# A change to a kernel

A Trainium2 kernel in Tile. Each change is traced through the code before it is run; then its result is given, and at the end why.

## The inputs

From the reference program:

~~~python
kernel_name = 'mk_macaron_d2_jaxref_r8_8c9dd1'
~~~

The reference program's inputs, by name, type and shape:

~~~text
L0_attn_x: float32 [4, 512, 128]
L0_attn_W_qkv: float32 [128, 3072]
L0_attn_RF: float32 [16, 64, 64]
L0_attn_W_out: float32 [1024, 128]
L0_attn_b_out: float32 [128]
L0_ffn_w_gate: float32 [16, 128]
L0_ffn_w1_e: float32 [16, 64, 128]
L0_ffn_w3_e: float32 [16, 64, 128]
L0_ffn_w2_e: float32 [16, 128, 64]
L0_ffn_w1_s: float32 [128, 128]
L0_ffn_w3_s: float32 [128, 128]
L0_ffn_w2_s: float32 [128, 128]
L1_attn_w_qkv: float32 [128, 3072]
L1_attn_w_o: float32 [1024, 128]
L1_attn_log_p: float32 [16, 1, 1]
L1_attn_log_a: float32 [16, 1, 1]
L1_attn_w1: float32 [32, 32]
L1_attn_b1: float32 [32]
L1_attn_w2: float32 [32, 16]
L1_attn_b2: float32 [16]
L1_ffn_Wg: float32 [128, 512]
L1_ffn_bg: float32 [512]
L1_ffn_Wu: float32 [128, 512]
L1_ffn_bu: float32 [512]
L1_ffn_Wd: float32 [512, 128]
L1_ffn_bd: float32 [128]
L1_ffn_Wq: float32 [128, 512]
L1_ffn_keys: float32 [4, 64, 2, 64]
L1_ffn_down_embed: float32 [512, 128]
L1_ffn_up_embed: float32 [512, 128]
~~~

## The kernel

This version passes the check below. Parts that the changes do not touch are left out, as marked.

~~~python
from contextlib import ExitStack
import numpy as np
import concourse.bass as bass
import concourse.tile as tile
from concourse import mybir
from concourse._compat import with_exitstack
from concourse.masks import make_identity
FP = mybir.dt.float32
AF = mybir.ActivationFunctionType
ALU = mybir.AluOpType
AX = mybir.AxisListType
PSUM = bass.MemoryType.PSUM
DRAM = bass.MemoryType.DRAM
P = 128
NB, SEQ, DIM = 4, 512, 128
NT = NB * SEQ // P
BT = SEQ // P
H, DH = 16, 64
NHP = H // 2
EPS_LN = 1e-5
NE, FE = 16, 64
NG = 4
NCH = NE * FE // P
PH, NK, TK, NX = 4, 64, 8, 512
NXC = NX // P
NEAR, NFAR = TK * NK, TK * TK
ALL = NEAR + NFAR
GQ = 8
XTOP = SEQ - GQ
RW = 640
KW = XTOP + P
GW = XTOP + 20
TW = XTOP + 72
ORDERED = {getattr(mybir.EngineType, e) for e in ("PE", "DVE", "Activation", "Pool")}
MASKED = -1.0e30
LOWEST = -3.0e38
TAKEN = -2.9e38
def bc(ap, axis, n):
    shape = list(ap.shape)
    shape.insert(axis, n)
    return ap.unsqueeze(axis).to_broadcast(shape)
def rows(q):
    a = q % 4 * 2 * H + q // 4
    return slice(a, a + 2 * H - 1, 2)
class Route:
    def __init__(u, net, i, sb, ps, tag, spare=False):
        u.net, u.nc, u.i, u.sb, u.ps, u.tag, u.spare = net, net.nc, i, sb, ps, tag, spare
    def best(u):
        nc, sb = u.nc, u.sb
        u.top8 = sb.tile([P, 2, PH, TK], FP, tag="best", name="best")
        for h in range(PH):
            nc.vector.max(u.top8[:, 1, h, :], u.sim[:, 1, h, :])
            nc.vector.max(u.top8[:, 0, h, :], u.sim[:, 0, h, TK:])
    def near(u):
        nc, sb = u.nc, u.sb
        u.al = sb.tile([P, PH, NEAR + 2 * NFAR], FP, tag="al", name="al")
        for h in range(PH):
            nc.gpsimd.tensor_tensor(
                u.al[:, h, :NEAR].rearrange("p (i j) -> p i j", j=NK),
                bc(u.sim[:, 0, h, :TK], 2, NK),
                bc(u.sim[:, 1, h], 1, TK),
                ALU.add,
            )
    def far(u):
        nc = u.nc
        for k, x in enumerate((u.top8[:, 0], u.sim[:, 0, :, :TK])):
            at = NEAR + k * NFAR
            nc.gpsimd.tensor_tensor(
                u.al[:, :, at : at + NFAR].rearrange("p h (i j) -> p h i j", j=TK),
                bc(x, 3, TK),
                bc(u.top8[:, 1], 2, TK),
                ALU.add,
            )
    def tops(u, *heads):
        if not heads[0]:
            u.top = u.sb.tile([P, PH, TK], FP, tag="top", name="top")
        for h in heads:
            u.nc.vector.max(u.top[:, h, :], u.al[:, h, NEAR:])
        if heads[-1] == PH - 1:
            u.least = u.sb.tile([P, PH], FP, tag="least", name="least")
            u.nc.vector.tensor_scalar(u.least, u.top[:, :, 0], -1.0, None, ALU.mult)
    def replace(u, *heads):
        if not heads[0]:
            u.rep = u.sb.tile([P, PH, ALL], FP, tag="rep", name="rep", bufs=1 if u.spare else 2)
        for h in heads:
            u.nc.vector.match_replace(
                u.rep[:, h, :], u.top[:, h, :], u.al[:, h, :ALL], LOWEST
            )
    def take(u, half):
        for h in (2 * half, 2 * half + 1):
            u.tops(h)
            u.replace(h)
    def norm8(u):
        nc, sb = u.nc, u.sb
        ex = sb.tile([P, PH, TK], FP, tag="ex", name="ex")
        u.z = sb.tile([P, PH], FP, tag="z", name="z")
        for h in range(PH):
            nc.scalar.activation(
                ex[:, h, :],
                u.top[:, h, :],
                AF.Exp,
                bias=u.least[:, h : h + 1],
                accum_out=u.z[:, h : h + 1],
            )
        nc.scalar.activation(u.z, u.z, AF.Ln)
    def shift(u):
        nc = u.nc
        nc.vector.tensor_tensor(u.z, u.least, u.z, ALU.subtract)
    def exps(u):
        nc = u.nc
        if u.spare:
            u.wt = u.al[:, :, :ALL]
        else:
            u.wt = u.sb.tile([P, PH, ALL], FP, tag="wt", name="wt")
        for h in range(PH):
            nc.scalar.activation(
                u.wt[:, h, :], u.al[:, h, :ALL], AF.Exp, bias=u.z[:, h : h + 1]
            )
    def select(u):
        u.nc.vector.scalar_tensor_tensor(u.wt, u.rep, TAKEN, u.wt, ALU.is_lt, ALU.mult)
    def heads(u):
        nc, sb = u.nc, u.sb
        nc.gpsimd.tensor_tensor(u.wt[:, 0:2], u.wt[:, 0:2], u.wt[:, 2:4], ALU.add)
        u.ws = sb.tile([P, ALL + 1], FP, tag="ws", name="ws", bufs=1 if u.spare else 2)
        nc.gpsimd.tensor_tensor(u.ws[:, :ALL], u.wt[:, 0], u.wt[:, 1], ALU.add)
        x = u.net.xs[u.i]
        nc.gpsimd.tensor_tensor(x, x, u.net.bd, ALU.add)
    def last(u):
        nc = u.nc
        ws = u.ws
        nc.vector.tensor_reduce(
            ws[:, ALL : ALL + 1], ws[:, NEAR - 1 : ALL], AX.X, ALU.add
        )
        nc.vector.tensor_copy(ws[:, NEAR - 1 : NEAR], ws[:, ALL : ALL + 1])
    def turn(u):
        nc, ps = u.nc, u.ps
        u.pw = ps.tile([P, NXC, P], FP, tag=u.tag, name="pw")
        for c in range(NXC):
            nc.tensor.transpose(u.pw[:, c, :], u.ws[:, c * P : (c + 1) * P], u.net.ident)
        u.po = ps.tile([P, DIM], FP, tag=u.tag, name="po")
# ... lines 141 to 148 left out
    def weigh(u):
        nc, sb = u.nc, u.sb
        u.cT = sb.tile([P, NXC, P], FP, tag="cT", name="cT", bufs=1 if u.spare else 2)
        nc.vector.tensor_tensor(u.cT, u.pw, u.sP, ALU.mult)
    def finish(u):
        nc = u.nc
        for c in range(NXC):
            nc.tensor.matmul(
                u.po, u.cT[:, c, :], u.net.up[:, c, :], start=False, stop=(c == NXC - 1)
            )
    def add(u):
        u.net.residual(u.i, u.po, 0.5)
class Net:
    def __init__(self, ctx, tc, t):
        self.tc, self.nc, self.t = tc, tc.nc, t
        nc = self.nc
        const = ctx.enter_context(tc.tile_pool(name="const", bufs=1, reuse_waits="tile"))
        self.const = const
        self.xs, self.pinned = [], False
        self.tokens()
        self.ident = const.tile([P, P], FP, tag="ident", name="ident")
        make_identity(nc, self.ident)
        self.nhalf = const.tile([P, BT], FP, tag="nhalf", name="nhalf")
        nc.vector.memset(self.nhalf, -0.5)
    def tokens(self):
        x_tok = self.t["x"].flatten_outer_dims()
        for i in range(NT):
            xi = self.const.tile([P, DIM], FP, tag=f"x{i}", name=f"x{i}")
            eng = self.nc.sync if i % 2 else self.nc.scalar
            eng.dma_start(xi, x_tok[i * P : (i + 1) * P, :])
            self.xs.append(xi)
    def load(self, pool, name, shape, src, eng=None):
        w = pool.tile(shape, FP, tag=name, name=name)
        ins = (eng or self.nc.sync).dma_start(w, src)
        if self.pinned:
            self.tc.keep_in_program_order(ins)
        return w
    def evac(self, k, out, in_):
        if k % 2:
            self.nc.vector.tensor_copy(out, in_)
        else:
            self.nc.scalar.copy(out, in_)
    def norm_T(self, blk, sb, ps, ps_tag, keep=None):
        return self.norm_T_apply(blk, sb, ps, ps_tag, self.norm_T_stats(blk, sb), keep)
    def norm_T_stats(self, blk, sb):
        nc = self.nc
        st = sb.tile([P, BT, 6], FP, tag="ln_st", name="ln_st")
        mv = sb.tile([P, BT, 2], FP, tag="ln_mv", name="ln_mv")
        for i in range(BT):
            nc.vector.bn_stats(st[:, i, :], self.xs[blk * BT + i])
            nc.vector.bn_aggr(mv[:, i, :], st[:, i, :])
        ve = sb.tile([P, BT], FP, tag="ln_ve", name="ln_ve")
        nc.gpsimd.tensor_scalar(ve, mv[:, :, 1], EPS_LN, None, ALU.add)
        rs = sb.tile([P, BT], FP, tag="ln_rs", name="ln_rs")
        nc.gpsimd.tensor_tensor(rs, ve, self.nhalf, ALU.pow)
        return mv, rs
    def norm_T_apply(self, blk, sb, ps, ps_tag, stats, keep=None, bufs=2):
        nc = self.nc
        mv, rs = stats
        pt = ps.tile([P, SEQ], FP, tag=ps_tag, name="ln_pt")
        for i in range(BT):
            if keep is None:
                xn = sb.tile([P, DIM], FP, tag="ln_xn", name="ln_xn")
# ... lines 212 to 217 left out
        xT = sb.tile([P, SEQ], FP, tag="ln_xT", name="ln_xT", bufs=bufs)
        nc.scalar.copy(xT, pt)
        return xT
    def norm_stats(self, i, sb):
        nc = self.nc
        st = sb.tile([P, 6], FP, tag="lt_st", name="lt_st")
        mv = sb.tile([P, 2], FP, tag="lt_mv", name="lt_mv")
        nc.vector.bn_stats(st, self.xs[i])
        nc.vector.bn_aggr(mv, st)
        rs = sb.tile([P, 1], FP, tag="lt_rs", name="lt_rs")
        nc.gpsimd.tensor_scalar(rs, mv[:, 1:2], EPS_LN, None, ALU.add)
        nc.gpsimd.tensor_tensor(rs, rs, self.nhalf[:, 0:1], ALU.pow)
        return mv, rs
    def norm_apply(self, i, sb, stats):
        mv, rs = stats
        xn = sb.tile([P, DIM], FP, tag="lt_xn", name="lt_xn")
        self.nc.vector.tensor_scalar(xn, self.xs[i], mv[:, 0:1], rs, ALU.subtract, ALU.mult)
        return xn
    def norm_turn(self, xn, sb, ps, tag="mm", bufs=2):
        pt = ps.tile([P, P], FP, tag=tag, name="lt_pt")
        self.nc.tensor.transpose(pt, xn, self.ident)
        xT = sb.tile([P, P], FP, tag="lt_xT", name="lt_xT", bufs=bufs)
        self.nc.scalar.copy(xT, pt)
        return xT
    def spread(self, sb, sd, parts):
        nc = self.nc
        d = sd.tile([NE, SEQ], FP, tag="rows", name="rows")
        for a, rows in parts:
            nc.sync.dma_start(d[rows, :], a)
        w = sb.tile([P, NE // 2, SEQ], FP, tag="spread", name="spread")
        for o in range(2):
            at = d[o::2, :]
            at = bass.AP(at.tensor, at.offset, [[0, DH], *at.ap])
            nc.sync.dma_start(w[o * DH : (o + 1) * DH], at)
        return w
    def residual(self, i, psum, scale):
        self.nc.vector.scalar_tensor_tensor(self.xs[i], psum, scale, self.xs[i], ALU.mult, ALU.add)
    def moe_weights(self, pool):
        t = self.t
        self.wg0 = self.load(pool, "wg0", [P, NE], t["w_gateT"])
        self.w1 = self.load(pool, "w1", [P, NE * FE + P], t["w1T"])
        self.w3 = self.load(pool, "w3", [P, NE * FE + P], t["w3T"], self.nc.scalar)
        self.w2 = self.load(
            pool, "w2", [P, NCH + 1, DIM], t["w2T"].rearrange("(c p) h -> p c h", p=P)
        )
        self.tri = self.load(pool, "tri", [P, NE, NE], t["tri"].partition_broadcast(P))
    def moe(self, between=None):
        nc, tc = self.nc, self.tc
        with (
            tc.tile_pool(name="m_sb", bufs=2, reuse_waits="tile") as sb,
            tc.tile_pool(name="m_d", bufs=2, space=DRAM) as sd,
            tc.tile_pool(name="m_ps", bufs=5, space=PSUM, reuse_waits="tile") as ps,
            tc.tile_pool(name="m_ps1", bufs=1, space=PSUM, reuse_waits="tile") as ps1,
            tc.tile_pool(name="m_po", bufs=2, space=PSUM, reuse_waits="tile") as pso,
        ):
            def gate(blk):
                xT = self.norm_T(blk, sb, ps, "mm")
                pl = ps1.tile([P, BT, NE], FP, tag="gate", name="pl")
# ... lines 276 to 279 left out
                s = sb.tile([P, BT, NE], FP, tag="s", name="s")
                nc.scalar.activation(s, pl, AF.Sigmoid)
                s4 = s.rearrange("p t (g k) -> p (t g) k", k=NE // NG)
                hi = sb.tile([P, BT * NG, 2], FP, tag="hi", name="hi")
                lo = sb.tile([P, BT * NG, 2], FP, tag="lo", name="lo")
                nc.vector.tensor_tensor(hi, s4[:, :, 0:4:2], s4[:, :, 1:4:2], ALU.max)
                nc.vector.tensor_tensor(lo, s4[:, :, 0:4:2], s4[:, :, 1:4:2], ALU.min)
                m1 = sb.tile([P, BT * NG], FP, tag="m1", name="m1")
                m2 = sb.tile([P, BT * NG], FP, tag="m2", name="m2")
                m3 = sb.tile([P, BT * NG], FP, tag="m3", name="m3")
# ... lines 290 to 293 left out
                gs = sb.tile([P, BT, NG], FP, tag="gs", name="gs")
                nc.vector.tensor_tensor(gs.rearrange("p t g -> p (t g)"), m1, m2, ALU.add)
                def rank(v, n, tag):
                    gt = sb.tile([P, BT, n, n], FP, tag=f"gt{tag}", name="gt", bufs=1)
                    eq = sb.tile([P, BT, n, n], FP, tag=f"eq{tag}", name="eq", bufs=1)
                    other, own = bc(v, 2, n), bc(v, 3, n)
                    tri = bc(self.tri[:, :n, :n], 1, BT)
                    nc.vector.tensor_tensor(eq, other, own, ALU.is_equal)
                    nc.gpsimd.tensor_tensor(eq, eq, tri, ALU.mult)
                    nc.vector.tensor_tensor(gt, other, own, ALU.is_gt)
                    nc.gpsimd.tensor_tensor(gt, gt, eq, ALU.add)
                    r = sb.tile([P, BT, n], FP, tag=f"rk{tag}", name="rk")
                    nc.vector.tensor_reduce(r, gt, AX.X, ALU.add)
                    return r
                ok = rank(gs, NG, "g")
                nc.vector.tensor_scalar(ok, ok, 1.5, None, ALU.is_lt)
                mk = sb.tile([P, BT, NE], FP, tag="mk", name="mk")
# ... lines 311 to 316 left out
                w = sb.tile([P, BT, NE], FP, tag="wsel", name="w")
# ... lines 318 to 325 left out
                ws = sb.tile([P, BT], FP, tag="ws", name="ws")
# ... lines 327 to 330 left out
                pc = ps1.tile([NE, SEQ], FP, tag="gate", name="pcT")
                for i in range(BT):
                    nc.tensor.transpose(pc[:, i * P : (i + 1) * P], w[:, i, :], self.ident)
                cT = sb.tile([NE, SEQ], FP, tag="cT", name="cT")
                nc.vector.tensor_copy(cT, pc)
                return xT, self.spread(sb, sd, [(cT, slice(0, NE))])
            def experts(blk, xT, cw):
                hT = sb.tile([P, NCH + 1, SEQ], FP, tag="hT", name="hT")
                for c in range(NCH + 1):
                    pg = ps.tile([P, SEQ], FP, tag="mm", name="pg")
                    nc.tensor.matmul(pg, self.w1[:, c * P : (c + 1) * P], xT, start=True, stop=True)
                    pu = ps.tile([P, SEQ], FP, tag="mm", name="pu")
                    nc.tensor.matmul(pu, self.w3[:, c * P : (c + 1) * P], xT, start=True, stop=True)
                    g = sb.tile([P, SEQ], FP, tag="g", name="g", bufs=4)
# ... lines 345 to 350 left out
                for i in range(BT):
                    po = pso.tile([P, DIM], FP, tag="po", name="po")
# ... lines 353 to 367 left out
    def linear_loads(self, pool):
        t = self.t
        self.wqkT = self.load(
            pool, "wqkT", [P, 2 * NHP, DIM], t["W_qkT"].rearrange("(c p) i -> p c i", p=P)
        )
        self.rf = self.load(pool, "rf", [P, NHP, DH], t["RFp"])
        self.wvT = self.load(pool, "wvT", [P, NHP, DIM], t["W_vT"].rearrange("(c p) i -> p c i", p=P))
        self.wout = self.load(
            pool, "wout", [P, NHP, DIM], t["W_out"].rearrange("(c p) o -> p c o", p=P)
        )
    def linear_fold(self, pool):
        nc, tc = self.nc, self.tc
        self.wf = wf = pool.tile([P, 2, H * DH], FP, tag="wf", name="wf")
        self.wvo = wvo = pool.tile([P, NHP, 2, DIM], FP, tag="wvo", name="wvo")
        self.bout = self.load(pool, "bout", [P, DIM], self.t["b_out"].partition_broadcast(P))
        self.tiny = pool.tile([P, 1], FP, tag="tiny", name="tiny")
        nc.vector.memset(self.tiny, 1e-6)
        with tc.tile_pool(name="af_ps", bufs=4, space=PSUM, reuse_waits="tile") as ps:
            for s in range(2):
                for odd in range(2):
                    r = slice(odd * DH, (odd + 1) * DH)
                    pf = ps.tile([P, NHP, DH], FP, tag="pf", name="pf")
# ... lines 390 to 399 left out
                    pw = ps.tile([P, NHP // 2, DIM], FP, tag="pf", name="pw")
# ... lines 401 to 406 left out
    def linear_attn(self):
        nc, tc, wf = self.nc, self.tc, self.wf
        with (
            tc.tile_pool(name="a_w", bufs=1, reuse_waits="tile") as wp,
            tc.tile_pool(name="a_sb", bufs=2, reuse_waits="tile") as sb,
            tc.tile_pool(name="a_d", bufs=2, space=DRAM) as sd,
            tc.tile_pool(name="a_ps", bufs=5, space=PSUM, reuse_waits="tile") as ps,
            tc.tile_pool(name="a_po", bufs=3, space=PSUM, reuse_waits="tile") as pso,
        ):
            kbs = []
            for j in range(2):
                kb = wp.tile([P, NHP, 32], FP, tag=f"kb{j}", name=f"kb{j}")
                nc.gpsimd.memset(kb, 0.0)
                kbs.append(kb)
            def features(b):
                xn = sb.tile([P, BT, DIM + 1], FP, tag="xn", name="xn")
# ... lines 423 to 427 left out
                phk = sb.tile([P, BT, H * DH], FP, tag="phk", name="phk", bufs=1)
                for i in range(BT):
                    for half in range(2):
                        cols = slice(half * SEQ, (half + 1) * SEQ)
                        pk = ps.tile([P, SEQ], FP, tag="mm", name="pk")
# ... lines 433 to 439 left out
                phq = sb.tile([P, NHP, SEQ], FP, tag="phq", name="phq")
                for c in range(NHP):
                    pq = ps.tile([P, SEQ], FP, tag="mm", name="pq")
# ... lines 443 to 447 left out
                U = sb.tile([P, NHP, DIM + 1], FP, tag="U", name="U")
                c0 = 0
                for k, n in enumerate((3, 3, 2)):
                    pu = pso.tile([P, n, DIM + 1], FP, tag="po", name="pu")
# ... lines 452 to 469 left out
                pd = pso.tile([P, SEQ], FP, tag="po", name="pd")
# ... lines 471 to 481 left out
                rd = sb.tile([P, SEQ], FP, tag="rd", name="rd")
# ... lines 483 to 490 left out
            def output(b, phq, U, rn):
                UT = sb.tile([P, NHP, P], FP, tag="UT", name="UT", bufs=1)
                M = sb.tile([P, NHP, DIM], FP, tag="M", name="M")
                for half in range(2):
                    cs = range(half * 4, half * 4 + 4)
                    pt = ps.tile([P, 4, P], FP, tag="mm", name="pt")
# ... lines 497 to 499 left out
                    pm = ps.tile([P, 4, DIM], FP, tag="mm", name="pm")
# ... lines 501 to 515 left out
                for i in range(BT):
                    py = pso.tile([P, DIM], FP, tag="po", name="py")
# ... lines 518 to 530 left out
    def peer_weights(self, pool, soon):
        t, nc = self.t, self.nc
        D = NX
# ... lines 534 to 542 left out
        self.wsim = pool.tile([P, 2 * PH * NK], FP, tag="wsim", name="wsim")
        self.wqT = self.load(soon, "wqT", [P, PH, DIM], t["WqT"].rearrange("(c p) i -> p c i", p=P))
        self.kT = self.load(soon, "keysT", [P, PH, NK], t["keysT"])
    def peer_fold(self):
        nc, tc = self.nc, self.tc
        with tc.tile_pool(name="pf_ps", bufs=1, space=PSUM, reuse_waits="tile") as ps:
            for odd in range(2):
                r = slice(odd * NK, (odd + 1) * NK)
                pm = ps.tile([P, PH, NK], FP, tag=f"pm{odd}", name="pm")
                for k in range(PH):
                    nc.tensor.matmul(
                        pm[:, k, :], self.wqT[r, k, :], self.kT[r, k, :], start=True, stop=True
                    )
                dst = self.wsim.rearrange("p (k o n) -> p k o n", o=2, n=NK)
                nc.vector.tensor_copy(dst[:, :, odd, :], pm)
    def peer(self, then):
        nc, tc = self.nc, self.tc
        with (
            tc.tile_pool(name="p_sb", bufs=2, reuse_waits="tile") as sb,
            tc.tile_pool(name="p_ps", bufs=4, space=PSUM, reuse_waits="tile") as ps,
            tc.manual_schedule(engines=ORDERED),
        ):
            blocks = {}
            class Block:
                def __init__(u, blk):
                    u.blk, u.sims = blk, []
                    u.stats = self.norm_T_stats(blk, sb)
                def norm(u):
                    u.xT = self.norm_T_apply(u.blk, sb, ps, "mm", u.stats, bufs=1)
                    u.hT = sb.tile([P, NXC, SEQ], FP, tag="hT", name="hT")
                    u.sP = sb.tile([P, NXC, SEQ], FP, tag="sP", name="sP")
                def quarter(u, c):
                    pq = ps.tile([P, 2 * PH * NK], FP, tag="mm", name="psim")
# ... lines 576 to 578 left out
                    sim = sb.tile([P, 2, PH, NK], FP, tag="sim", name="sim", bufs=4)
# ... lines 580 to 582 left out
                    pg = ps.tile([P, SEQ], FP, tag="mm", name="pg")
                    nc.tensor.matmul(pg, self.wg[:, cols], u.xT, start=True, stop=True)
                    pd = ps.tile([P, SEQ], FP, tag="mm", name="pd")
                    nc.tensor.matmul(pd, self.downT[:, cols], u.xT, start=True, stop=True)
                    pu = ps.tile([P, SEQ], FP, tag="mm", name="pu")
                    nc.tensor.matmul(pu, self.wu[:, cols], u.xT, start=True, stop=True)
                    g = sb.tile([P, SEQ], FP, tag="g", name="g")
# ... lines 590 to 649 left out
    def attn_weights(self, pool, first):
# ... lines 651 to 656 left out
        self.w1s = pool.tile([P, H2], FP, tag="w1s", name="w1s")
        self.b1 = pool.tile([P, 1], FP, tag="b1", name="b1")
# ... lines 659 to 662 left out
        self.w2b = pool.tile([P, H, 2], FP, tag="w2b", name="w2b")
# ... lines 664 to 666 left out
    def distances(self, pool, sb, sd, keep):
        nc, t = self.nc, self.t
        self.kz = pool.tile([P, KW], FP, tag="kz", name="kz")
        R = RW // P * H
        lp = sb.tile([R, 2], FP, tag="lp", name="lp")
        b2 = sb.tile([R, 1], FP, tag="b2", name="b2")
# ... lines 673 to 675 left out
        def log1p(out, y, n, tag):
            u = sb.tile([R, n], FP, tag=f"u{tag}", name="u")
            d = sb.tile([R, n], FP, tag=f"d{tag}", name="d")
            nc.vector.tensor_scalar(u, y, 1.0, None, ALU.add)
            nc.vector.tensor_scalar(d, u, -1.0, 1e-30, ALU.add, ALU.max)
            nc.vector.reciprocal(d, d)
            nc.vector.tensor_tensor(d, d, y, ALU.mult)
            nc.scalar.activation(u, u, AF.Ln)
            nc.vector.tensor_tensor(out, u, d, ALU.mult)
        ab = sb.tile([R, 2], FP, tag="ab", name="ab")
# ... lines 686 to 688 left out
        sp = sb.tile([R, 2], FP, tag="sp", name="sp")
        log1p(sp, ab, 2, "s")
        pos = sb.tile([R, 2], FP, tag="pos", name="pos")
# ... lines 692 to 694 left out
        r = sb.tile([R, P], FP, tag="r", name="r")
        log1p(r, y, P, "r")
        nc.vector.tensor_scalar(r, r, sp[:, 0:1], -1.0, ALU.mult, ALU.mult)
        r2 = sb.tile([R, P], FP, tag="r2", name="r2")
        nc.vector.tensor_scalar(r2, r, b2, None, ALU.add)
        nc.gpsimd.memset(r2[SEQ // P * H :, :], MASKED)
        rows1 = sd.tile([H, RW], FP, tag="rows1", name="rows1")
        rows2 = sd.tile([H, RW], FP, tag="rows2", name="rows2")
# ... lines 703 to 707 left out
        self.near = keep.tile([4, H, TW], FP, tag="near", name="near")
        for q in range(4):
            nc.sync.dma_start(self.near[q], rows1[:, 3 - q : 3 - q + TW])
    def peer_and_scores(self, sd):
        nc, tc = self.nc, self.tc
        with (
            tc.tile_pool(name="q_1", bufs=1, reuse_waits="tile") as s1,
            tc.tile_pool(name="q_sb", bufs=2, reuse_waits="tile") as sb,
            tc.tile_pool(name="q_s", bufs=4, reuse_waits="tile") as ss,
            tc.tile_pool(name="q_ps2", bufs=2, space=PSUM, reuse_waits="tile") as ps2,
        ):
            kT = {}
            class Tile:
                def __init__(u, n):
                    u.n, (u.b, u.ib) = n, divmod(n, BT)
                    u.J = (u.ib + 1) * P
                    u.stats = self.norm_stats(n, sb)
                def norm(u):
                    u.xn = self.norm_apply(u.n, sb, u.stats)
                def turned(u, ps):
                    u.xT = self.norm_turn(u.xn, sb, ps)
                def rotate(u, s, ps):
                    if not s:
                        dst = u.q = s1.tile([P, 4, 2, P], FP, tag="q", name="q")
                    else:
                        if not u.ib:
                            kT[u.b] = s1.tile([P, 4, 2, SEQ], FP, tag="k", name="k")
# ... lines 735 to 738 left out
                    for i in range(2):
                        p = ps.tile([P, 2, 2, P], FP, tag="mm", name="p")
# ... lines 741 to 749 left out
                        t1 = ss.tile([P, 2, 2, P], FP, tag="t1", name="t1", bufs=2)
                        t2 = ss.tile([P, 2, 2, P], FP, tag="t2", name="t2", bufs=2)
                        flat = [x.rearrange("p t a i -> p (t a) i") for x in (t1, t2, p)]
                        nc.vector.tensor_tensor(flat[0], flat[2], cos, ALU.mult)
                        nc.vector.tensor_tensor(flat[1], flat[2], sin, ALU.mult)
                        u.ts.append((t1, t2))
                def rotated(u, s):
                    for i, (t1, t2) in enumerate(u.ts):
                        to = u.dst[:, 2 * i : 2 * i + 2]
                        nc.gpsimd.tensor_tensor(to[:, :, 0], t1[:, :, 0], t2[:, :, 1], ALU.subtract)
                        nc.gpsimd.tensor_tensor(to[:, :, 1], t1[:, :, 1], t2[:, :, 0], ALU.add)
                def values_in(u, ps):
                    v = ss.tile([P, H * DH], FP, tag="st", name="v")
                    for half in range(2):
                        pv = ps.tile([P, SEQ], FP, tag="mm", name="pv")
                        w = slice((4 + half) * SEQ, (5 + half) * SEQ)
                        nc.tensor.matmul(pv, u.xT, self.aw[:, w], start=True, stop=True)
                        nc.scalar.copy(v[:, half * SEQ : (half + 1) * SEQ], pv)
                    u.v = sd.tile([P, H * DH], FP, tag="V", name="V")
                    nc.sync.dma_start(u.v, v)
                def scores(u, t):
                    J = u.J
                    if not t:
                        u.S = sd.tile([P, H, SEQ], FP, tag="S", name="S")
                    u.pq = pq = [ps2.tile([P, 2, SEQ], FP, tag="two", name="pq") for _ in range(2)]
# ... lines 775 to 785 left out
                def copies(u, t):
                    J = u.J
                    for o in range(2):
                        st = ss.tile([P, 2, SEQ], FP, tag="st", name="st")
                        x = u.pq[o][:, :, :J]
                        nc.scalar.mul(st[:, :, :J], x, DH**-0.5)
                        h = 4 * t + 2 * o
                        nc.sync.dma_start(u.S[:, h : h + 2, :J], st[:, :, :J])
            self.tiles = []
            class Then:
                def __init__(u, ps):
                    u.ps = ps
                def stats(u, n):
                    if 0 <= n < NT:
                        self.tiles.append(Tile(n))
                def norm(u, n):
                    if 0 <= n < NT:
                        self.tiles[n].norm()
                def turned(u, n):
                    if 0 <= n < NT:
                        self.tiles[n].turned(u.ps)
                def rotate(u, n, s):
                    if 0 <= n < NT:
                        self.tiles[n].rotate(s, u.ps)
                def rotated(u, n, s):
                    if 0 <= n < NT:
                        self.tiles[n].rotated(s)
                def scores(u, n, t):
                    if 0 <= n < NT:
                        self.tiles[n].scores(t)
                def copies(u, n, t):
                    if 0 <= n < NT:
                        self.tiles[n].copies(t)
                def values_in(u, n):
                    if 0 <= n < NT:
                        self.tiles[n].values_in(u.ps)
            self.peer(Then)
    def attn(self, out):
        nc, tc = self.nc, self.tc
        with (
            tc.tile_pool(name="t_1", bufs=1, reuse_waits="tile") as s1,
            tc.tile_pool(name="t_sb", bufs=2, reuse_waits="tile") as sb,
            tc.tile_pool(name="t_f", bufs=10, reuse_waits="tile") as sf,
            tc.tile_pool(name="t_e", bufs=2, reuse_waits="tile") as se,
            tc.tile_pool(name="t_d", bufs=4, space=DRAM) as sd,
            tc.tile_pool(name="t_ph", bufs=1, space=PSUM, reuse_waits="tile") as psh,
            tc.tile_pool(name="t_ps", bufs=4, space=PSUM, reuse_waits="tile") as ps,
            tc.manual_schedule(engines=ORDERED),
        ):
            vs = {}
            class Pair:
                def __init__(u, unit, g0):
                    u.unit, u.t, u.g0, u.n = unit, unit.t, g0, (4, 2, 1, 1)[unit.t.ib]
                    g1 = g0 + 2 * u.n - 1
                    u.gs = [g1 - k for k in range(2 * u.n)]
                    u.q0 = unit.q0 + g1 * GQ
                    u.J = u.t.ib * P + u.q0 + GQ
                    u.off = XTOP - u.t.ib * P - u.q0
                def load_hidden(u):
                    J, m = u.J, 4 * u.n
                    w = rows4.pop(0)
                    rows4.append(w)
                    if u.n == 1:
                        if w not in fixed:
                            fixed.append(w)
                            x = self.near
                            nc.sync.dma_start(
                                w[1::2],
                                bass.AP(x.tensor, x.offset, [[TW, 4 * H], [0, m], [1, GW]]),
                            )
                        x, to = u.t.S[u.q0 + 4 : u.q0 + 8], w[0::2, 0, u.off : u.off + J]
                        nc.sync.dma_start(
                            bass.AP(to.tensor, to.offset, [to.ap[0], [GW + 4, m], [1, J]]),
                            bass.AP(
                                x.tensor, x.offset, [[SEQ, 4 * H], [-4 * H * SEQ, m], [1, J]]
                            ),
                        )
                        ats = [u.off + 4 * s for s in range(m)]
                        u.G = [w[:, s : s + 1, a : a + J] for s, a in enumerate(ats)]
                        return
                    if w in fixed:
                        fixed.remove(w)
                    G = w.rearrange("p m j -> p (m j)")[:, : 4 * SEQ]
                    G = G.rearrange("p (m j) -> p m j", m=m)
                    for x, at, step in (
                        (u.t.S[u.q0 + 4 : u.q0 + 8], 0, -4 * H * SEQ),
                        (self.near[:, :, u.off :], u.off, 4),
                    ):
                        kind = int(step > 0)
                        pitch = (SEQ, TW)[kind]
                        nc.sync.dma_start(
                            G[kind::2, :, :J],
                            bass.AP(x.tensor, x.offset, [[pitch, 4 * H], [step, m], [1, J]]),
                        )
                    u.G = [G.rearrange("p (n s) w -> p s n w", s=4)[:, s, :, :J] for s in range(4)]
                def load(u):
                    J, m = u.J, 2 * u.n
                    u.F = sf.tile([P, m, SEQ // u.n], FP, tag="F", name="F")
                    for half in range(2):
                        x = u.t.S[u.q0 + 4 * half : u.q0 + 4 * half + 4]
                        nc.sync.dma_start(
                            u.F[half::2, :, :J],
                            bass.AP(
                                x.tensor, x.offset, [[SEQ, 4 * H], [-GQ * H * SEQ, m], [1, J]]
                            ),
                        )
                def masks(u):
                    J = u.J
                    base = self.kz[:, u.off : u.off + J]
                    win = bass.AP(base.tensor, base.offset, [base.ap[0], [GQ, 2 * u.n], [1, J]])
                    nc.gpsimd.tensor_tensor(u.F[:, :, :J], u.F[:, :, :J], win, ALU.add)
                    if J < u.t.J:
                        nc.gpsimd.memset(u.F[:, :, J : u.t.J], 0.0)
                def mix1(u, busy):
                    J, n, u.busy = u.J, u.n, busy
                    ph = psh.tile([P, 4, n, SEQ // n], FP, tag="four", name="ph")
                    for x in range(4):
                        for r in range(4):
                            at = slice(32 * r, 32 * (r + 1))
                            nc.tensor.matmul(
                                ph[32 * x : 32 * (x + 1), r, :, :J],
                                self.w1s[at],
                                u.G[x ^ 1][at],
                                start=True,
                                stop=True,
                                tile_position=(32 * r, 32 * x),
                            )
                    u.ht = sb.tile([P, 4, n, SEQ // n], FP, tag="ht", name="ht")
                    x, ht = ph[:, :, :, :J], u.ht[:, :, :, :J]
                    if busy:
                        nc.vector.tensor_copy(ht, x)
                        x = ht
                    nc.scalar.activation(ht, x, AF.Gelu, bias=self.b1)
                def mix2(u):
                    J = u.J
                    pf = [ps.tile([P, u.n, SEQ // u.n], FP, tag="one", name="pf") for _ in range(2)]
                    for r in range(4):
                        for c in range(2):
                            at = slice(c * DH, (c + 1) * DH)
                            nc.tensor.matmul(
                                pf[c][32 * r : 32 * (r + 1), :, :J],
                                self.w2b[at].rearrange("p h a -> p (h a)"),
                                u.ht[at, r, :, :J],
                                start=True,
                                stop=True,
                                tile_position=(c * DH, 32 * r),
                            )
                    mn = u.unit.mn
                    for k, g in enumerate(u.gs):
                        F = u.F[:, k, :J]
                        nc.vector.tensor_tensor_reduce(
                            F,
                            pf[k % 2][:, k // 2, :J],
                            F,
                            -1.0,
                            -LOWEST,
                            ALU.add,
                            ALU.min,
                            mn[:, g : g + 1],
                        )
                def exps(u):
                    mn, sm = u.unit.mn, u.unit.sm
                    for k, g in enumerate(u.gs):
                        F = u.F[:, k, : u.J]
                        nc.scalar.activation(
                            F,
                            F,
                            AF.Exp,
                            bias=mn[:, g : g + 1],
                            scale=-1.0,
                            accum_out=sm[:, g : g + 1],
                        )
                def turn(u):
                    nj, m = u.t.ib + 1, 2 * u.n
                    if not u.g0:
                        wT = s1.tile([P, BT * H * DH], FP, tag="wT", name="wT")
# ... lines 962 to 965 left out
                    for j0 in range(0, nj, j1):
                        js = range(j0, min(j0 + j1, nj))
                        for s0 in range(0, m, w):
                            pt = ps.tile([P, SEQ], FP, tag="one", name="pt")
                            for j in js:
                                for s in range(w):
                                    at = ((j - j0) * w + s) * P
                                    nc.tensor.transpose(
                                        pt[:, at : at + P],
                                        u.F[:, m - 1 - s0 - s, j * P : (j + 1) * P],
                                        self.ident,
# ... lines 977 to 986 left out
            class Unit:
                def __init__(u, t, q0):
                    u.t, u.q0, u.nq = t, q0, P if t.ib < 2 else P // 2
                    u.ng = u.nq // GQ
                    u.mn = sb.tile([P, u.ng], FP, tag="mn", name="mn", bufs=3)
                    u.parts = [Pair(u, g) for g in range(0, u.ng, (8, 4, 2, 2)[t.ib])]
                def softmax(u):
                    u.sm = sb.tile([P, u.ng], FP, tag="sm", name="sm", bufs=2)
                    for p in u.parts:
                        p.exps()
                def invert(u):
                    nc.vector.reciprocal(u.sm, u.sm)
                def norms(u):
                    pn = ps.tile([u.ng, P], FP, tag="one", name="pn")
                    nc.tensor.transpose(pn, u.sm, self.ident)
                    sT = sb.tile([u.ng, H, 2, 4], FP, tag="sT", name="sT")
                    nc.vector.tensor_copy(sT, pn.rearrange("g (r h q) -> g h q r", h=H, q=2))
                    d = sd.tile([H, u.nq], FP, tag="sd", name="sd")
# ... lines 1005 to 1007 left out
                    u.rn = sb.tile([P, NHP, u.nq], FP, tag="rn", name="rn")
                    for o in range(2):
                        at = d[o::2, :]
                        at = bass.AP(at.tensor, at.offset, [[0, DH], *at.ap])
                        nc.sync.dma_start(u.rn[o * DH : (o + 1) * DH], at)
                def values(u):
                    nj, nq = u.t.ib + 1, P // 2
                    if not u.q0:
                        u.t.aT = s1.tile([P, NHP, P], FP, tag="aT", name="aT")
                    for x in range(0, u.nq, nq):
                        po = ps.tile([P, NHP, nq], FP, tag="one", name="po")
# ... lines 1019 to 1035 left out
            def project(t):
                py = ps.tile([P, DIM], FP, tag="one", name="py")
                for c in range(NHP):
                    nc.tensor.matmul(
                        py,
                        t.aT[:, c, :],
                        self.awo[:, c, :],
                        start=(c == 0),
                        stop=(c == NHP - 1),
                    )
                self.residual(t.n, py, 1.0)
            rows4 = [s1.tile([P, 4, GW], FP, tag=f"rows4_{k}", name="rows4") for k in range(3)]
            fixed = []
            class Experts(Route):
                def __init__(u, i):
                    Route.__init__(u, self, i, se, ps, "one", True)
                    u.stats = self.norm_stats(i, se)
                def norm(u):
                    u.xn = self.norm_apply(u.i, se, u.stats)
                def turned(u):
                    u.xT = self.norm_turn(u.xn, se, ps, "one", 4)
                def keys(u):
                    pq = ps.tile([P, 2 * PH * NK], FP, tag="one", name="psim")
                    nc.tensor.matmul(pq, u.xT, self.wsim, start=True, stop=True)
                    u.sim = se.tile([P, 2, PH, NK], FP, tag="sim", name="sim", bufs=1)
                    nc.scalar.copy(u.sim.rearrange("p a h k -> p (a h k)"), pq)
                def dense(u):
                    u.pd = pd = psh.tile([P, 4, NXC, P], FP, tag="four", name="pd")
                    for k, w in enumerate((self.downT, self.wg, self.wu)):
                        for c in range(NXC):
                            nc.tensor.matmul(
                                pd[:, k, c, :],
                                w[:, c * P : (c + 1) * P],
                                u.xT,
                                start=True,
                                stop=True,
                            )
                    u.sP = se.tile([P, NXC, P], FP, tag="sP", name="sP", bufs=1)
                    u.hT = se.tile([P, NXC, P], FP, tag="hT", name="hT", bufs=1)
                    nc.scalar.activation(u.sP, pd[:, 0], AF.Silu)
                    for c in range(NXC):
                        nc.scalar.activation(
                            u.hT[:, c, :], pd[:, 1, c, :], AF.Silu, bias=self.bg[:, c : c + 1]
                        )
                def gate(u):
                    for c in range(NXC):
                        nc.vector.scalar_tensor_tensor(
                            u.hT[:, c, :],
                            u.pd[:, 2, c, :],
                            self.bu[:, c : c + 1],
                            u.hT[:, c, :],
                            ALU.add,
                            ALU.mult,
                        )
                def store(u):
                    nc.sync.dma_start(out[u.i * P : (u.i + 1) * P, :], self.xs[u.i])
                    stored.append(u.i)
            units = [Unit(t, q) for t in self.tiles for q in range(0, P, P if t.ib < 2 else P // 2)]
            pairs = [p for u in units for p in u.parts]
            todo, middle, late, stored = {}, {}, {}, []
            def at(k, f, *a):
                todo.setdefault(k, []).append((f, a))
            waiting, mixed, turns = list(pairs), {}, []
            ready, routed, last_u = [], None, None
            dense, busy, k = -1, False, 0
            def load(n):
                if n < len(pairs):
                    pairs[n].load_hidden()
                    pairs[n].load()
            def values_of(t):
                v = s1.tile([P, H * DH], FP, tag="v", name="v", bufs=6)
                nc.sync.dma_start(v, t.v)
                vs[t.n] = v
            def finished(t):
                u = Experts(t.n)
                at(k + 1, u.norm)
                end(k + 1, u.turned)
                end(k + 2, ready.append, u)
            def end(k, f, *a):
                late.setdefault(k, []).append((f, a))
            def run(todo):
                for f, a in todo.pop(k, ()):
                    f(*a)
            load(0)
            load(1)
            waiting[0].masks()
            while len(stored) < NT:
                if waiting and dense != k:
                    load(len(pairs) - len(waiting) + 2)
                second = mixed.pop(k - 2, None)
                if second and second is second.unit.parts[0] and not second.unit.q0:
                    values_of(second.t)
                if second and not second.busy:
                    second.mix2()
                run(todo)
                if turns and turns[0][1] <= k:
                    p = turns.pop(0)[0]
                    p.turn()
                    if p is p.unit.parts[-1]:
                        n = max(k + 1, p.unit.end + 5)
                        at(n, p.unit.values)
                        if p.unit.q0 + p.unit.nq == P:
                            at(n + 1, project, p.t)
                            end(n + 1, finished, p.t)
                run(middle)
                if second and second.busy:
                    second.mix2()
                if dense == k:
                    last_u.dense()
                elif waiting:
                    p = waiting.pop(0)
                    p.mix1(busy)
                    mixed[k], busy = p, False
                    if waiting:
                        waiting[0].masks()
                run(late)
                full = second.unit if second and second is second.unit.parts[-1] else None
                experts = fresh = None
                if routed and k >= routed.soonest and (full or not waiting and not mixed):
                    experts, routed = routed, None
                busy = busy or full is not None or experts is not None
                if not routed and ready:
                    routed = fresh = ready.pop(0)
                    fresh.soonest = k + 4
                    fresh.keys()
                if experts:
                    nc.scalar.preload_act_table_set("natural_log_exp_and_others")
                    experts.norm8()
                if full:
                    full.softmax()
                    full.end = k
                    end(k + 2, full.invert)
                    at(k + 3, full.norms)
                    turns.extend((p, k + 2) for p in full.parts)
                if experts:
                    u = last_u = experts
                    dense = k + 3
                    middle.setdefault(k + 1, []).extend(
                        [(u.replace, (2, 3)), (u.shift, ()), (u.exps, ())]
                    )
                    middle[k + 4] = [(u.gate, ())]
                    end(k + 4, u.select)
                    end(k + 4, u.heads)
                    end(k + 6, u.last)
                    middle.setdefault(k + 7, []).extend(
                        (g, ()) for g in (u.turn, u.weigh, u.finish)
                    )
                    end(k + 7, u.add)
                    at(k + 11, u.store)
                if fresh:
                    u = fresh
                    end(k + 1, u.near)
                    at(k + 2, u.best)
                    end(k + 2, u.far)
                    end(k + 3, u.tops, 0, 1, 2, 3)
                    end(k + 4, u.replace, 0, 1)
                k += 1
@with_exitstack
def net(ctx: ExitStack, tc: tile.TileContext, t: dict, out: bass.AP):
    nc = tc.nc
    n = Net(ctx, tc, t)
    aw = ctx.enter_context(tc.tile_pool(name="aw", bufs=1, reuse_waits="tile"))
    pw = ctx.enter_context(tc.tile_pool(name="pw", bufs=1, reuse_waits="tile"))
    nd = ctx.enter_context(tc.tile_pool(name="nd", bufs=1, space=DRAM))
    projections = ExitStack()
    qw = projections.enter_context(
        tc.tile_pool(name="qw", bufs=1, side="right", reuse_waits="tile")
    )
    with tc.tile_pool(name="mw", bufs=1, reuse_waits="tile") as mw:
        n.moe_weights(mw)
        with (
            tc.tile_pool(name="lw", bufs=1, reuse_waits="tile") as lw,
            tc.tile_pool(name="k_sb", bufs=1, reuse_waits="tile") as ks,
            tc.tile_pool(name="k_d", bufs=1, space=DRAM) as kd,
        ):
            def between(ps):
                n.pinned = True
                n.distances(aw, ks, kd, nd)
                n.linear_loads(lw)
                n.peer_weights(pw, mw)
                n.attn_weights(aw, qw)
                n.pinned = False
            n.moe(between)
            n.linear_fold(mw)
# ... lines 1220 to 1222 left out
    with tc.tile_pool(name="sd", bufs=NT, space=DRAM) as sd:
# ... lines 1224 to 1226 left out
def rope_tables():
    f = np.float32
    inv = f(1.0) / np.power(f(10000.0), np.arange(0, DH, 2, dtype=f) / f(DH))
    ang = np.outer(np.arange(SEQ, dtype=f), inv).astype(f).T
    return np.concatenate([np.cos(ang)] * 4), np.concatenate([np.sin(ang)] * 4)
def laid_out(i):
    def cat(*a):
        return np.concatenate(a, axis=1)
# ... lines 1235 to 1266 left out
def kernel(**inputs):
    import concourse.bacc as bacc
    from concourse.bass_utils import run_bass_kernel_spmd as run
    nc = bacc.Bacc("TRN2", target_bir_lowering=False, num_devices=1)
    arrays, t = {}, {}
    for name, a in laid_out({k: np.asarray(v) for k, v in inputs.items()}).items():
        arrays[f"in_{name}_dram"] = a
        dt = mybir.dt.from_np(a.dtype)
        t[name] = nc.dram_tensor(f"in_{name}_dram", a.shape, dt, kind="ExternalInput").ap()
    out = nc.dram_tensor("out_0_dram", (NB, SEQ, DIM), FP, kind="ExternalOutput").ap()
    with tile.TileContext(nc) as tc:
        net(tc, t, out)
    r = run(nc, [arrays], core_ids=[0])
    return r.results[0]["out_0_dram"]
~~~

## The check

Each version is built for the chip and then run in the instruction-level simulator with its race detector on. The run must end, and the outputs must be finite and agree with the reference within bounds. A version can fail by a data race, a semaphore race, a deadlock, NaN or inf, wrong values, a read of memory that it has not written, or a refusal by the build. The simulator fills memory that was never written with NaN and refuses most reads of bytes that still belong to an earlier tile. Tile gives a tile its slot at its first write; tiles of one tag take their slots in the order in which the code first writes them, while other ready work may be reordered; a deadlock over slots is found when the kernel is built.

## Change 1, to the kernel above

~~~diff
--- before.py
+++ after.py
@@ -911,11 +911,12 @@
                                 tile_position=(32 * r, 32 * x),
                             )
                     u.ht = sb.tile([P, 4, n, SEQ // n], FP, tag="ht", name="ht")
-                    x, ht = ph[:, :, :, :J], u.ht[:, :, :, :J]
+                    u.x, ht = ph[:, :, :, :J], u.ht[:, :, :, :J]
                     if busy:
-                        nc.vector.tensor_copy(ht, x)
-                        x = ht
-                    nc.scalar.activation(ht, x, AF.Gelu, bias=self.b1)
+                        nc.vector.tensor_copy(ht, u.x)
+                        u.x = ht
+                def gelu(u):
+                    nc.scalar.activation(u.ht[:, :, :, : u.J], u.x, AF.Gelu, bias=self.b1)
                 def mix2(u):
                     J = u.J
                     pf = [ps.tile([P, u.n, SEQ // u.n], FP, tag="one", name="pf") for _ in range(2)]
@@ -1092,7 +1093,7 @@
                     stored.append(u.i)
             units = [Unit(t, q) for t in self.tiles for q in range(0, P, P if t.ib < 2 else P // 2)]
             pairs = [p for u in units for p in u.parts]
-            todo, middle, late, stored = {}, {}, {}, []
+            todo, middle, weights, late, stored = {}, {}, {}, {}, []
             def at(k, f, *a):
                 todo.setdefault(k, []).append((f, a))
             waiting, mixed, turns = list(pairs), {}, []
@@ -1110,7 +1111,7 @@
                 u = Experts(t.n)
                 at(k + 1, u.norm)
                 end(k + 1, u.turned)
-                end(k + 2, ready.append, u)
+                end(k + 4, ready.append, u)
             def end(k, f, *a):
                 late.setdefault(k, []).append((f, a))
             def run(todo):
@@ -1140,12 +1141,17 @@
                 run(middle)
                 if second and second.busy:
                     second.mix2()
+                first = None
                 if dense == k:
                     last_u.dense()
+                    middle.setdefault(k + 1, []).insert(0, (last_u.gate, ()))
                 elif waiting:
-                    p = waiting.pop(0)
-                    p.mix1(busy)
-                    mixed[k], busy = p, False
+                    first = waiting.pop(0)
+                    first.mix1(busy)
+                    mixed[k], busy = first, False
+                run(weights)
+                if first:
+                    first.gelu()
                     if waiting:
                         waiting[0].masks()
                 run(late)
@@ -1163,17 +1169,16 @@
                     experts.norm8()
                 if full:
                     full.softmax()
-                    full.end = k
-                    end(k + 2, full.invert)
-                    at(k + 3, full.norms)
+                    full.end = k + int(experts is not None)
+                    late.setdefault(full.end + 2, []).insert(0, (full.invert, ()))
+                    at(full.end + 3, full.norms)
+                    if dense == k + 1 and waiting:
+                        dense = k + 2
                     turns.extend((p, k + 2) for p in full.parts)
                 if experts:
                     u = last_u = experts
-                    dense = k + 3
-                    middle.setdefault(k + 1, []).extend(
-                        [(u.replace, (2, 3)), (u.shift, ()), (u.exps, ())]
-                    )
-                    middle[k + 4] = [(u.gate, ())]
+                    dense = k + 3 if waiting else k + 1
+                    weights[k + 1] = [(u.replace, (2, 3)), (u.shift, ()), (u.exps, ())]
                     end(k + 4, u.select)
                     end(k + 4, u.heads)
                     end(k + 6, u.last)
~~~

### Trace

**Step 1. The hunks in order.**
- Hunk 1: `mix1` keeps its source as `u.x`, and the Gelu moves to a new method `gelu`. It touches `ph` (psh "four", 1 buffer) and `ht` (2 buffers).
- Hunk 2: a new dict `weights`.
- Hunk 3: `ready.append` goes from `k + 2` to `k + 4`. It affects how long "lt_xT" (4 buffers) lives.
- Hunk 4: at a dense step the gate is inserted at the head of `middle[k + 1]`. `run(weights)` stands between `mix1` and `gelu`.
- Hunk 5: `full.end` may be k+1, `invert` and `norms` follow it, and a dense step due at k+1 can slip to k+2. With `waiting` empty, `dense = k + 1` instead of k+3. `replace`/`shift`/`exps` go to `weights[k + 1]`. It touches se tags "sP", "hT" (`bufs=1`), "rep", "al" and "z".

**Step 2. Does the split Gelu read the right bytes?** `u.x` is set in `mix1` to the `ph` view, or to `ht` after `nc.vector.tensor_copy(ht, u.x)`. `first.gelu()` runs in the same iteration. Only `weights` lies between, and `replace`, `shift` and `exps` take no "four" or "ht" tile. The `ht` of pair k is read by `mix2` at k+2, before `mix1` of k+2, so two buffers suffice. The operands of the activation are unchanged. Closed.

**Step 3. Do the moved weights keep their order?** For experts at k, `top` and `replace(0, 1)` are written by late[kf+3] and late[kf+4] (kf is the fresh step), and `soonest = kf + 4` with `run(late)` ahead of the experts test. `norm8` is at k, and `shift` and `exps` at k+1. `select` is at late k+4. The next route's `near` comes at late k+1 at the earliest, after `run(weights)`, and takes the other "al" buffer. "rep" has one buffer: the next `replace(0, 1)` is in late[k+4] at the earliest, registered after `select`. Closed by the order of the `end` calls.

**Step 4. Is `invert` still after `exps` of the unit?** `softmax` runs at k, `invert` in late[end+2], `norms` at end+3. Values come at `max(k + 1, p.unit.end + 5)`, later than `norms`. "sm" has two buffers, and fulls are 2 or more steps apart: fulls at 50 and 52 (computed below) give `invert` at late 53 and 54 and `norms` at 54 and 55. The next full is at 57. Closed.

**Step 5. The step numbers by hand.** Parts per unit: 2, 4, then 4+4 and 4+4 for ib 0 to 3. A pair mixed at j gives its full at j+2.
- Tile 0: pairs 0, 1; full 3; turns 5, 6; values 8; `finished` in late 9; ready 13; `keys` 13; soonest 17.
- Tile 1: full 7, ready 18. Unit 2a full 11, 2b full 15 (too early for soonest 17), 3a full 19. So experts 0 at 19, dense 22, fresh 1 at 19.
- 3b full 23: experts 1 at 23, dense 26. Tile 4 full 26; fresh 2 at 26. Tile 5 pairs 25, 27, 28, 29, full 31: experts 2 at 31, dense 34. Tile 3 ready 34, fresh 34. 6a full 35, 6b full 40: experts 3 at 40. 7a full 44: experts 4, dense 47. 7b pairs 44, 45, 46, 48, full 50: experts 5, dense 53. Fresh 6 at 51.
- Tile 8 full 52: `dense == k + 1`, so dense becomes 54. Tile 9 pairs 51, 52, 53, 55, full 57: experts 6, dense 60. Fresh 7 at 61. 10b full 66: experts 7. 11a full 70: experts 8. 11b full 76: experts 9. From 50 on this repeats with a period of 26.

**Step 6. The last trips.** Experts 10 at 83, 11 at 92 (14b full), 12 at 96 (15a full), whose dense is at 99. Fresh 13 is at 96. 15b takes pairs at 96, 97, 98, 100 and is full at 102, so experts 13 is at 102 with `waiting` empty: dense = 103. Its `turn`, `weigh`, `finish` are in middle[109].
Tile 14: full 92, end 93, turns 94 to 97, values 98, `finished` in late 99, ready 103. `routed` is None then, so fresh 14 is at 103 with soonest 107. At 107 nothing waits and `mixed` is empty: experts 14 at 107, and dense = 108.

**Step 7. Does dense 13 at 103 disturb experts 12?** The `turn`/`weigh`/`finish` of 12 are in middle[103] (96+7). `run(middle)` comes before `last_u.dense()` in an iteration, so sP and hT of 12 are read first. Closed, with no step to spare.

**Step 8. Does dense 14 at 108 disturb experts 13?** `u.sP = se.tile(... tag="sP", name="sP", bufs=1)` is first written by `nc.scalar.activation(u.sP, pd[:, 0], AF.Silu)` at 108. The only slot belongs to sP of 13, which `nc.vector.tensor_tensor(u.cT, u.pw, u.sP, ALU.mult)` reads in middle[109]. So the ACT write at 108 waits for a DVE instruction written at 109.
Could DVE reach that `weigh` first? At 108 the new line `middle.setdefault(k + 1, []).insert(0, (last_u.gate, ()))` puts the gate of 14 at the head of middle[109], ahead of `turn`, `weigh` and `finish` of 13. The gate is `nc.vector.scalar_tensor_tensor` on `u.hT`, which needs the Silu writes of hT of 14. Those are ACT instructions after the sP write in program order.
The circle: sP 14 on ACT waits for `weigh` 13 on DVE; `weigh` 13 stands behind gate 14 on DVE; gate 14 waits for hT 14 on ACT; hT 14 stands behind sP 14. `tc.manual_schedule(engines=ORDERED)` names DVE and Activation, so neither order is free. The Trainium skill's PSUM page also says ScalarE and VectorE queues are strict FIFO.

**Step 9. Is the old distance the safe one?** With `dense = k + 3` the dense step of 14 would be 110 at the earliest, after middle[109]. The shortcut `k + 1` is safe only from k' = k+6 on, and here 107 - 102 = 5. A shift of `dense` cannot occur, since it needs `waiting`.

**Step 10. Remaining places.** "lt_xT" holds four: at step 87 the pending ones are 11 and perhaps 12, so it does not run out. The parts left out (lines 141 to 148, `turn`, `values`) may add readers of hT, but cannot remove the printed read of sP in `weigh`.

**Step 11. Weighing.** The Gelu split, the moved weights and the inversion order close. The tail of the loop does not: experts 13 and 14 are five steps apart and share a single sP slot. The cycle is in the program order, holds on every schedule, and would be met while slots are assigned at build time. The forecast is a deadlock.

Verdict before the run: it deadlocks (chance of passing: 5 in 100).

### Result

The version deadlocked.

~~~text
DeadlockException: Deadlock detected!
Tile sP_14548 (needed by I-14550, InstActivation from kernel.py::1076) is waiting for a slot of tag 'sP' (without tag= or offset=, a tile's tag is its name) of pool 't_e' (bufs=1); all of that tag's slots are held by sP_14347.
If the tiles on a line above must be live at the same time, raise bufs= for their tag or give some of them another tag.
  line 1282, in kernel: with tile.TileContext(nc) as tc:
~~~

## Trying a fix

Step 8 found this fault. The message names tag 'sP' of pool 't_e' with bufs=1: sP_14548, needed by activation I-14550 at line 1076, waits for sP_14347. They fit experts 14, dense at 108, and experts 13, whose `weigh` is in middle[109].

~~~diff
--- before.py
+++ after.py
@@ -1099,5 +1099,5 @@
             waiting, mixed, turns = list(pairs), {}, []
             ready, routed, last_u = [], None, None
-            dense, busy, k = -1, False, 0
+            dense, busy, k, free = -1, False, 0, 0
             def load(n):
                 if n < len(pairs):
@@ -1178,5 +1178,6 @@
                 if experts:
                     u = last_u = experts
-                    dense = k + 3 if waiting else k + 1
+                    dense = k + 3 if waiting else max(k + 1, free)
+                    free = k + 7
                     weights[k + 1] = [(u.replace, (2, 3)), (u.shift, ()), (u.exps, ())]
                     end(k + 4, u.select)
~~~

`free` holds the step of the previous route's `weigh`, and `run(middle)` precedes `dense`. Experts 13 keep 103; experts 14 move to 109, with their gate in middle[110]. Routes are at least four steps apart, so `dense` never passes k + 3 here and the gate stays ahead of `turn`. No space is added, and "lt_xT" is next written in late 110. The remaining risk is a second fault, such as a slot wait or a race, hidden behind the deadlock. Chance of passing: 84 in 100.

The patched version passed the check.

The run confirms that the patched order builds and passes the check; the passing result does not print the steps 103 and 109, and the version was not run on a chip. The patch cures the fault. It gives up one step of the earlier start for experts 14 and keeps `k + 1` for experts 13. The printed code shows no other place to mend. No run tested the change's hunks one by one.

## Why change 1 failed

The rule comes from the code and the message: with one slot, the last read of the old tile must not stand behind work that needs the new one on an engine held to program order.

In the kernel before the change the next experts come at least four steps later (`fresh.soonest = k + 4`). So `k + 3` put their `dense` at least seven steps after the previous experts step, and `run(middle)`, which holds the old `weigh`, came first even in that iteration.

On a chip. The build stops while the instructions are being ordered, so no program exists and nothing reaches a chip.

The trace in hindsight. The forecast was right. Step 8 decided it, on the numbers of step 6: 102 + 7 = 109 against 107 + 1 = 108. The recount of the loop gives the same experts steps 83, 92, 96, 102 and 107, and the bound of step 9, six steps apart against the five found, holds. Which experts own the two tiles rests on the recount. Step 10 tests "lt_xT" at step 87 alone; the recount finds at most three pending tiles, 11, 12 and 13, from step 91. The patched version shows that the Gelu split, the moved weights and the inversion order pass the check together. The left-out lines carried no weight in the finding.

To carry over. When a change makes a stage of a software pipeline start earlier, even if only at the loop's tail, compute for each tag the step of the new tile's first write against the step of the last read of the tile whose slot it takes (with `bufs=1`, the tile just before it), using the smallest distance between those two items. Also check what has been put ahead of that read on its in-order engine.
